# A change to a kernel

A Trainium2 kernel in raw Bass. Each change is traced through the code before it is run; then its result is given, and at the end why.

## The inputs

From the reference program:

~~~python
kernel_name = 'mk_adaln_d1_jaxref_r8_0dc757'
~~~

The reference program's inputs, by name, type and shape:

~~~text
L0_attn_x: float32 [8, 512, 256]
L0_attn_w_in: float32 [1280, 256]
L0_attn_w_out: float32 [256, 256]
L0_ffn_w_gate_up: float32 [2048, 256]
L0_ffn_w_proj: float32 [256, 1024]
L0_c: float32 [8, 256]
L0_wmod: float32 [256, 1536]
~~~

## The kernel

This version passes the check below. Parts that the changes do not touch are left out, as marked.

~~~python
import numpy as np
import concourse.bass as bass
from concourse import mybir
from contextlib import ExitStack
def adaln_attention_ffn_kernel(nc, x, w_in, w_out, w_gate_up, w_proj, c, wmod, gate_rows, out):
    fp32, fp16, bf16, i32 = mybir.dt.float32, mybir.dt.float16, mybir.dt.bfloat16, mybir.dt.int32
    ALU, ACT, AX = mybir.AluOpType, mybir.ActivationFunctionType, mybir.AxisListType
    P = 128
    B, S, D = x.shape
    HID = w_gate_up.shape[0] // 2
    NT = S // P
    NC = D // P
    NM = w_in.shape[0] // P
    NH = HID // P
    HEADS, CHUNK, GROUP = 16, 64, 64
    HD = D // HEADS
# ... lines 17 to 23 left out
    SCALE_MIN = float(np.asarray(1e-8, dtype=mybir.dt.np(bf16)).astype(np.float32))
    TERN_MAX = 1.25
    SIGNS = -0x7FFF8000
# ... lines 27 to 30 left out
    with ctx:
        def sb(name, shape, dt=fp32):
            return ctx.enter_context(nc.sbuf_tensor(name, shape, dt))
        def sem(name):
            return ctx.enter_context(nc.semaphore(name))
        x_all = sb("x_all", [P, B, NT, D])
        ident = sb("ident", [P, P])
        ident16 = sb("ident16", [P, P], bf16)
        ones = sb("ones", [P, P])
# ... lines 40 to 45 left out
        wguT = sb("wguT", [P, NC, 2 * HID], bf16)
        wprojT = sb("wprojT", [P, NH, D], bf16)
        gates = sb("gates", [P, 2, B, D])
        cols_h1 = sb("cols_h1", [P, B, 2 * NC])
        cols_p = sb("cols_p", [P, B, NM])
        cols_f = sb("cols_f", [P, B, 2 * NC + 3])
        one_col = sb("one_col", [P, 3])
# ... lines 53 to 65 stand in the diff
        peak_diag = sb("peak_diag", [B, 4, B])
        peaks = sb("peaks", [P, 4, B])
        row_peak = sb("row_peak", [P, NM])
        row_bits = sb("row_bits", [P, NM], i32)
        row_scale = sb("row_scale", [P, NM], i32)
# ... lines 71 to 78 left out
        w_peak = sb("w_peak", [P, 1])
        w_peak1 = sb("w_peak1", [1, 1])
        w_peak_all = sb("w_peak_all", [P, 1])
# ... lines 82 to 85 left out
        xn1 = sb("xn1", [P, NT, D])
        ffn_in = sb("ffn_in", [P, 3, NC * S])
        xn2 = ffn_in[:, 0].rearrange("p (t d) -> p t d", d=D)
        h1 = sb("h1", [P, NC, S])
        h1_hi = sb("h1_hi", [P, NC, S], fp16)
        h1_lo = sb("h1_lo", [P, NC, S], fp16)
# ... lines 92 to 96 left out
        now_f = sb("now_f", [P, 2 * NC + 3])
# ... lines 98 to 109 left out
        QH = P // HD
# ... lines 111 to 120 left out
        hidden_all = sb("hidden_all", [P, 2, 6 * S])
        hid_hl = hidden_all[:, :, :].rearrange("p a b -> p (a b)")[:, 0:8 * S].bitcast(fp16).rearrange(
            "p (m t k c) -> p m t k c", m=NH, t=NT, k=2)
        pick = sb("pick", [P, 2, P])
        late = wraw[:, :].rearrange("p (n s) -> p n s", s=S)
# ... lines 126 to 134 stand in the diff
        mod = early[:, 0:6 * D].rearrange("b (k d) -> b k d", d=D)
        c_sb, c_act = early[:, 6 * D:7 * D], early[:, 7 * D:8 * D]
        gsign, gclamp = ffn_g[0:B, 0:2], ffn_g[0:B, 2:4]
        ring = [ctx.enter_context(nc.psum_tensor(f"ring{n}", [P, S], fp32)) for n in range(4)]
        turn = [ctx.enter_context(nc.psum_tensor(f"turn{n}", [P, S], fp32)) for n in range(NC)]
        rows = [ctx.enter_context(nc.psum_tensor(f"rows{n}", [P, S], fp32)) for n in range(2)]
        c_in, win_in, wout_in = sem("c_in"), sem("win_in"), sem("wout_in")
        wmod_in = [sem(f"wmod_in{n}") for n in range(3)]
# ... lines 143 to 148 stand in the diff
        gates_stored, gates_in = sem("gates_stored"), [sem("ga_in"), sem("gb_in")]
        peak_ok, peaks_ps, cols_ok = sem("peak_ok"), sem("peaks_ps"), sem("cols_ok")
        row_scales, win_scaled = sem("row_scales"), [sem("win_scaled_v"), sem("win_scaled_s")]
# ... lines 152 to 161 stand in the diff
        t1_ps, t2_ps = sem("t1_ps"), sem("t2_ps")
        h1_act, h1_ok, h2_act, h2_ok = sem("h1_act"), sem("h1_ok"), sem("h2_act"), sem("h2_ok")
        proj_ps, proj_read = sem("proj_ps"), sem("proj_read")
        nowp_ok, nowh_ok, nowf_ok = sem("nowp_ok"), sem("nowh_ok"), sem("nowf_ok")
        kv_ok, gated_ok = sem("kv_ok"), sem("gated_ok")
        v_at = sem("v_at")
        qsum_ps, qms_ok, seed_ok, newton, qrs_ok, qrs_ps, q_scaled = (
            sem("qsum_ps"), sem("qms_ok"), sem("seed_ok"), sem("newton"), sem("qrs_ok"), sem("qrs_ps"), sem("q_scaled"))
        qwide_ok = sem("qwide_ok")
        y_ok, wo_ps, x1_ok, wga_ok = sem("y_ok"), sem("wo_ps"), sem("x1_ok"), sem("wga_ok")
        gate_ps, up_ps, silu_ok, hid_ok = sem("gate_ps"), sem("up_ps"), sem("silu_ok"), sem("hid_ok")
        hi_ok, lo_ok = sem("hi_ok"), sem("lo_ok")
# ... lines 174 to 185 stand in the diff
        STEPS = 4
        T2_AT = 6
        QSUM_AT = 0
# ... lines 189 to 196 stand in the diff
            def load_wmod(n):
                sp.dma_start(wmod_sb[:, :, n * S:(n + 1) * S],
                             wmod[:, n * S:(n + 1) * S].rearrange("(n p) m -> p n m", p=P)).then_inc(wmod_in[n], 16)
            sp.dma_start(c_sb[:, :], c).then_inc(c_in, 16)
            sp.dma_start(win[:, :, :], w_in.rearrange("(n p) m -> p n m", p=P)).then_inc(win_in, 16)
            load_wmod(0)
            sp.dma_start(x_all[:, 0], x[0].rearrange("(n p) m -> p n m", p=P)).then_inc(x_in[0], 16)
            load_wmod(1)
# ... lines 205 to 214 stand in the diff
                sp.dma_start(gate_rows[n], gclamp[:, n]).then_inc(gates_stored, 16)
                sp.wait_ge(gates_stored, 16 * (n + 1))
                sp.dma_start(gates[:, n, :, :].rearrange("p b d -> p (b d)"),
                             gate_rows[n].rearrange("b d -> (b d)").partition_broadcast(P)).then_inc(gates_in[n], 16)
            x_rows = out.rearrange("b (n p) m -> b p n m", p=P)
            with sp.Fori(0, B - 1) as b:
                sp.wait_ge(out_ok, b + 1)
                sp.dma_start(x_rows[bass.ds(b, 1)].rearrange("b p n m -> p (b n) m"),
                             x_all[:, bass.ds(b, 1)].rearrange("p b n m -> p (b n) m")).then_inc(stored, 16)
# ... lines 224 to 240 left out
        def _(pool):
# ... lines 242 to 250 left out
            pool.affine_select(out=ident[:, :], in_=ones[:, :], compare_op=ALU.is_equal, fill=0.0, base=0,
                               pattern=[[-1, P]], channel_multiplier=1).then_inc(ident_ok, 1)
            pool.affine_select(out=head_sum[:, :], in_=ones[:, 0:QH], compare_op=ALU.is_ge, fill=0.0,
                               base=0, pattern=[[-HD, QH]], channel_multiplier=1).then_inc(sel_ok, 1)
# ... lines 255 to 260 stand in the diff
                                   ALU.pow).then_inc(ln_rstd[k], 1)
            def query_norm(b):
                pool.wait_ge(seed_ok, b + 1)
                n0 = b * 3 * STEPS
                pool.tensor_tensor(q_rs[:, :].bitcast(i32), seed[:, :], seed_add[:, :].to_broadcast([P, QN]), ALU.add).then_inc(newton, 1)
                for k in range(3):
                    at = n0 + 1 + k * STEPS
                    pool.wait_ge(newton, at)
# ... lines 269 to 293 left out
            def clamp_gate(n):
                done = 4 * n
# ... lines 296 to 300 left out
                pool.wait_ge(gc_steps, done + 2)
                pool.tensor_tensor(gclamp[:, n], g, gsign[:, n], ALU.mult).then_inc(gc_steps, 1)
                pool.wait_ge(gc_steps, done + 3)
                pool.tensor_scalar(gclamp[:, n], gclamp[:, n], 1.0, GATE_MIN, ALU.mult, ALU.max).then_inc(gc_steps, 1)
                pool.wait_ge(gc_steps, done + 4)
                pool.tensor_tensor(gclamp[:, n], gclamp[:, n], gsign[:, n], ALU.mult).then_inc(gc_ok, 1)
            inverse_std(0, 0)
            clamp_gate(0)
# ... lines 309 to 318 stand in the diff
            hidden_rs(0)
            with pool.Fori(2, B - 1) as i:
# ... lines 321 to 325 left out
        def _(act):
# ... lines 327 to 329 left out
            for kind in WIN_ORDER:
                m = 2 * kind + 1
                act.activation(win[:, m, :], win[:, m, :], ACT.Copy,
                               scale=row_scale[:, m:m + 1].bitcast(fp32)).then_inc(win_scaled[1], 1)
            def mod_rows(n):
                act.wait_ge(mod_ps, n + 1)
                act.activation(mod[:, 2 * n:2 * n + 2, :].rearrange("b k d -> b (k d)"), mod_bank[n][0:B, :],
                               ACT.Copy).then_inc(mod_ok, 1)
            def win_high(j):
                kind = WIN_ORDER[j]
                act.wait_ge(win_ps, j + 1)
# ... lines 341 to 354 stand in the diff
                act.activation(hh_hi[:, h], turn[h][:, :], ACT.Identity, bias=now[:, NC + h:NC + h + 1],
                               scale=now[:, h:h + 1]).then_inc(done, 1)
            def take(now, table, b, done):
                act.activation(now[:, :], row_of(table, b), ACT.Copy).then_inc(done, 1)
            def modulate1(b):
                if not isinstance(b, int) or b > 0:
                    take(now_h1, cols_h1, b, nowh_ok)
                    act.wait_ge(nowh_ok, b)
# ... lines 363 to 369 stand in the diff
                act.wait_ge(nowp_ok, b + 1)
                for n, m in enumerate(ORDER):
                    kind, h = m // NC, m % NC
                    act.wait_ge(proj_ps, b * NM + n + 1)
                    src, scale = ring[n % 4][:, :], now_p[:, m:m + 1]
                    if kind == A:
                        ins = act.activation(decay[:, h], src, ACT.Tanh, bias=one_col[:, 0:1], scale=scale)
                    elif kind == K:
                        ins = act.activation(kv[:, h], src, ACT.Tanh, scale=scale)
                    elif kind == V:
                        ins = act.activation(v_t[:, h], src, ACT.Copy, scale=scale)
                    elif kind == G:
                        ins = act.activation(gate[:, h], src, ACT.Tanh, scale=scale)
                    else:
# ... lines 384 to 389 stand in the diff
                            act.wait_ge(t2_ps, f + 1)
                        modulate_half(n - T2_AT + 1, h2, h2_hi, now_f, h2_act)
            def query_ms(b):
                act.wait_ge(qsum_ps, b + 1)
                act.activation(q_nms[:, :], rows[0][:, 0:QN], ACT.Identity, bias=one_col[:, 2:3], scale=-0.5 / HD)
                act.activation(q_ms[:, :], rows[0][:, 0:QN], ACT.Identity, bias=one_col[:, 1:2],
                               scale=1.0 / HD).then_inc(qms_ok, 1)
            def query_widen(b):
                act.wait_ge(qrs_ok, b + 1)
                act.activation(q_rs_wide[:, :].rearrange("p (q e) -> p q e", e=HD),
                               q_rs[:, :].unsqueeze(2).to_broadcast([P, QN, HD]), ACT.Copy).then_inc(qwide_ok, 1)
            def silu(f, m):
                act.wait_ge(gate_ps, f * NH + m + 1)
                act.activation(silu_g[:, m % 2], ring[2 * ((m + 1) % 2)][:, :], ACT.Silu,
                               scale=now_f[:, 2 * NC:2 * NC + 1]).then_inc(silu_ok, 1)
            def high(f, m):
# ... lines 406 to 430 stand in the diff
                        query_ms(b)
                    if m == WIDEN_AT and b is not None:
                        query_widen(b)
                high(f, NH - 1)
                if following is not None:
                    modulate1(following)
                if not isinstance(f, int) or f < B - 1:
                    act.wait_ge(hid_ok, (f + 1) * NH)
                    act.wait_ge(hms_ok, f + 1)
                    take(now_f, cols_f, f + 1, nowf_ok)
            mod_rows(0)
            for j in range(5):
                win_high(j)
# ... lines 444 to 476 stand in the diff
            projections(B - 1, B - 2)
            ffn(B - 2, B - 1)
            act.wait_ge(nowf_ok, B)
# ... lines 480 to 483 left out
        def _(dve):
            own = [0]
            def link(ins):
                own[0] += 1
                ins.then_inc(v_setup, 1)
                dve.wait_ge(v_setup, own[0])
# ... lines 490 to 546 left out
            def normalise(k, b, dst, tiles=range(NT), after=0, signal=False):
                dve.wait_ge(ln_rstd[k], b + 1 + after)
                for t in tiles:
                    ins = dve.tensor_scalar(dst[:, t], x_of(b)[:, t], meanvar[:, k, t, 0:1], rstd[:, k, t:t + 1],
                                            ALU.subtract, ALU.mult)
                if signal or tiles[-1] == NT - 1:
                    ins.then_inc(ln_xn[k], 1)
            def low_parts(n, hh, hh_hi, hh_lo, act_done, done, halves=range(NC)):
                for h in halves:
                    dve.wait_ge(act_done, (n * NC + h + 1) * 2)
                    dve.tensor_tensor(hh_lo[:, h], hh[:, h], hh_hi[:, h], ALU.subtract).then_inc(done, 1)
            def recurrence_prefix(b):
                for h in range(NC):
                    dve.wait_ge(proj_read, b * NM + h + 1)
                    dve.tensor_scalar(decay[:, h], decay[:, h], 0.5, 0.5, ALU.mult, ALU.add).then_inc(v_at, 1)
                    dve.wait_ge(v_at, b * V_AT + 4 * h + 1)
                    dve.tensor_scalar(decay[:, h], decay[:, h], 0.6, 0.9995, ALU.max, ALU.min).then_inc(v_at, 1)
                    dve.wait_ge(v_at, b * V_AT + 4 * h + 2)
                    dve.tensor_scalar(restart[:, h, 0:S:CHUNK], decay[:, h, 0:S:CHUNK], 1.0 / GUARD, None,
                                      ALU.mult).then_inc(v_at, 1)
                    dve.wait_ge(v_at, b * V_AT + 4 * h + 3)
                    dve.tensor_tensor_scan(prefix[:, h], decay[:, h], restart[:, h], 0.0, ALU.mult, ALU.max).then_inc(v_at, 1)
            def recurrence(b):
                for h in range(NC):
                    dve.wait_ge(proj_read, b * NM + 5 + h)
                    dve.tensor_tensor(kv[:, h], kv[:, h], v_t[:, h], ALU.mult).then_inc(kv_ok, 1)
                for h in range(NC):
                    dve.wait_ge(kv_ok, b * NC + h + 1)
                    if h == 0:
                        dve.wait_ge(v_at, b * V_AT + 4 * NC)
                    dve.scalar_tensor_tensor(kv[:, h], prefix[:, h], 1.0, kv[:, h], ALU.min, ALU.mult).then_inc(v_at, 1)
                for h in range(NC):
                    dve.wait_ge(v_at, b * V_AT + 4 * NC + h + 1)
                    dve.tensor_tensor_scan(memory[:, h], decay[:, h], kv[:, h], 0.0, ALU.mult, ALU.add).then_inc(v_at, 1)
            def query_seed(b):
                dve.wait_ge(qms_ok, b + 1)
                dve.tensor_scalar(seed[:, :], q_ms[:, :].bitcast(i32), 1, -1, ALU.logical_shift_right,
                                  ALU.bitwise_xor).then_inc(seed_ok, 1)
# ... lines 585 to 610 left out
            def first_residual(b, halves=range(2)):
                for n in halves:
                    dve.wait_ge(wo_ps, b * 2 + n + 1)
                    xs = x_of(b)[:, 2 * n:2 * n + 2]
                    dve.tensor_tensor(xs, xs, ring[2 + n][:, :].rearrange("p (t d) -> p t d", d=D),
                                      ALU.add).then_inc(x1_ok, 1)
            def second_ln(b):
                dve.wait_ge(x1_ok, 2 * b + 2)
                dve.memset(tick[0:1, 0:1], 0.0)
                ln_statistics(1, b)
# ... lines 621 to 667 left out
            def win_low(j):
                kind = WIN_ORDER[j]
                at = slice(2 * kind * P, 2 * (kind + 1) * P)
                dve.wait_ge(winhi_ok, j + 1)
                dve.tensor_tensor(win_lo[:, :, at].rearrange("p c (m k) -> p m c k", k=P),
                                  win_bank[j][:, :].rearrange("p (m c k) -> p m c k", c=NC, k=P),
                                  win_hi[:, :, at].rearrange("p c (m k) -> p m c k", k=P),
                                  ALU.subtract).then_inc(winlo_ok, 1)
            for j in range(3):
                win_low(j)
# ... lines 678 to 702 stand in the diff
                    if m == 0 and b is not None:
                        query_seed(b)
                    if 1 <= m <= NC and b is not None:
# ... lines 706 to 718 stand in the diff
                        normalise(0, following, xn1, range(XN_TILES))
                low(f, NH - 1)
                if following is not None:
                    normalise(0, following, xn1, range(XN_TILES, NT))
            def step(b, f, last=False):
# ... lines 724 to 734 left out
                if not last:
                    hidden_squares(f)
                    low_parts(b + 1, h1, h1_hi, h1_lo, h1_act, h1_ok)
# ... lines 738 to 747 stand in the diff
                link(dve.tensor_scalar(bound[:, 2], bound[:, 2], 2.0 ** -14, None, ALU.max))
                link(dve.tensor_scalar(bound_bits[:, 2], bound[:, 2].bitcast(i32), EXP_MASK, None, ALU.bitwise_and))
                exp_to_scale(pow2[:, 2], bound_bits[:, 2], 6)
                sG = pow2[:, 2].bitcast(fp32)
                link(dve.tensor_tensor(hid_scale[:, :], sG, sG, ALU.mult))
                link(dve.tensor_tensor(hid_scale2[:, :], hid_scale[:, :], hid_scale[:, :], ALU.mult))
# ... lines 754 to 804 stand in the diff
            query_scale(1)
            combine(1)
            hidden_squares(0)
            low_parts(2, h1, h1_hi, h1_lo, h1_act, h1_ok)
# ... lines 809 to 841 left out
        def _(pe):
# ... lines 843 to 861 left out
            def turn_modulation(n):
                pe.wait_ge(peak_ok, n + 1)
                for i, k in enumerate(((SA, CA), (SB, CB))[n]):
                    for h in range(NC):
                        at = (2 * i + h) * B
# ... lines 867 to 870 left out
            def turn_tokens(src, done, tiles=range(NT)):
                for h in range(NC):
                    for t in tiles:
                        mm = pe.transpose(turn[h][:, t * P:(t + 1) * P], src[:, t, h * P:(h + 1) * P], ident[:, :])
                if tiles[-1] == NT - 1:
                    mm.then_inc(done, 1)
            def ln_turn1(b):
                pe.wait_ge(ln_xn[0], b + 1)
                turn_tokens(xn1, t1_ps)
# ... lines 880 to 886 stand in the diff
                    if f is None and n != 9:
                        pe.wait_ge(winlo_ok, n + 1 if n < 4 else 5 if n == 8 else 4)
                    if n == T2_AT and f is not None:
                        ln_turn2(f)
                    if n >= 4:
                        pe.wait_ge(proj_read, b * NM + n - 3)
                    elif n >= 2 and f is not None:
                        pe.wait_ge(x1_ok, f * 2 + n - 1)
                    k = 0
                    for h in range(NC):
                        if n == 0:
                            pe.wait_ge(h1_ok, b * NC + h + 1)
                        w_hi, w_lo = win_hi[:, h, m * P:(m + 1) * P], win_lo[:, h, m * P:(m + 1) * P]
                        for w, r in ((w_hi, h1_hi), (w_hi, h1_lo), (w_lo, h1_hi)):
# ... lines 901 to 906 stand in the diff
                    for h in range(NC):
                        at = (j * NC + h) * QH
                        mm = pe.matmul(rows[0][:, at:at + QH], q_sq[:, h, j * P:(j + 1) * P], head_sum[:, :],
                                       start=True, stop=True)
                mm.then_inc(qsum_ps, 1)
            def query_spread(b):
                pe.wait_ge(qwide_ok, b + 1)
                for h in range(NC):
                    for j in range(NT):
                        at = (j * NC + h) * P
                        mm = pe.transpose(turn[h][:, j * P:(j + 1) * P], q_rs_wide[:, at:at + P], ident[:, :])
# ... lines 918 to 952 left out
            def down(f, tiles):
                for t in tiles:
                    n = t // 2
                    k = 0
                    for m in range(NH):
                        if t == 0 and m in (0, NH - 2, NH - 1):
                            done = max(m + 1, NH - 2)
                            pe.wait_ge(lo_ok, f * NH + done)
                        for part in range(2):
                            mm = pe.matmul(rows[n][:, (t % 2) * D:(t % 2 + 1) * D],
                                           hid_hl[:, m, t, part], wprojT[:, m, :],
# ... lines 964 to 985 stand in the diff
                pe.wait_ge(q_scaled, b * NC + NC)
                ln_turn1(b + 1)
# ... lines 988 to 994 stand in the diff
            turn_modulation(0)
            for j in range(2, 4):
                turn_win(j)
            pe.wait_ge(mod_ok, 1)
            turn_win(4)
            ln_turn1(0)
# ... lines 1001 to 1046 stand in the diff
                project(b, b - 1)
                for m in range(NH):
                    gate_up(b - 1, m, b)
# ... lines 1050 to 1075 left out
def kernel(**inputs):
# ... lines 1077 to 1082 left out
    for name in _INS:
        a = _np.ascontiguousarray(inputs[name])
        arrays[f"in_{name}_dram"] = a
        args.append(nc.dram_tensor(f"in_{name}_dram", a.shape, _mybir.dt.from_np(a.dtype), kind="ExternalInput").ap())
    args.append(nc.dram_tensor("gate_rows_dram", (2, 8, 256), _mybir.dt.float32, kind="Internal").ap())
    for i, (shape, dtype) in enumerate(_OUTS):
        dt = _mybir.dt.from_np(_np.dtype(dtype))
        args.append(nc.dram_tensor(f"out_{i}_dram", shape, dt, kind="ExternalOutput").ap())
# ... lines 1091 to 1093 left out
~~~

## The check

Each version is built for the chip and then run in the instruction-level simulator with its race detector on. The run must end, and the outputs must be finite and agree with the reference within bounds. A version can fail by a data race, a semaphore race, a deadlock, NaN or inf, wrong values, a read of memory that it has not written, or a refusal by the build. The simulator fills memory that was never written with NaN and refuses most reads of bytes that still belong to an earlier tile. The race detector takes semaphore waits and drains, with what follows from them, as order. Queue order serves between TensorE's matmuls and transposes, except in the row-tile case below; on another engine it does not order a compute instruction's write after an earlier compute instruction's read, whatever the distance. It also counts as data races, when nothing orders them, two engines on one PSUM bank and 32-partition quadrant, reads included; two matmuls from different row tiles of one tiling mode into one bank and quadrant; and two Pool instructions in which different Q7 cores both read or both write the same 16 partitions, the cores being counted from each operand's start partition. A wait on an engine's compute instruction covers its earlier compute instructions. Most reads of SBUF or PSUM bytes last written under another tensor's name are refused, padding included.

## Change 1, to the kernel above

~~~diff
--- before.py
+++ after.py
@@ -53,13 +53,10 @@
         tick = sb("tick", [1, 2])
         newton_add = sb("newton_add", [P, 1])
         wout = wprojT[:, 0:4, :].rearrange("p m d -> p (m d)").bitcast(fp32).rearrange("p (c d) -> p c d", d=D)
-        NG_U, NG_P = 2 * HID // P * D // GROUP, D // P * HID // GROUP
         WU, WP = 2 * HID // P * D, D // P * HID
+        WUNIT = 2 * S
         wraw = sb("wraw", [P, WU + WP])
-        wmag = wraw[:, 0:WU // 2].bitcast(bf16)
-        wtern = [wraw[:, at:at + WU // 8].bitcast(bf16) for at in (3 * WU // 4, 7 * WU // 8, WU)]
-        gsum = sb("gsum", [P, NG_U + NG_P])
-        gscale = sb("gscale", [P, NG_U + NG_P], bf16)
+        block_mean = sb("block_mean", [P, P], bf16)
         cT = sb("cT", [P, NC, B])
         modT = sb("modT", [P, 8, B])
         peak = sb("peak", [B, 4])
@@ -126,9 +123,21 @@
         hid = late[:, 0:NH]
         silu_g = late[:, NH:NH + 2]
         hid_ms, hid_rs = late[:, NH + 3, 0:NT], late[:, NH + 3, NT:2 * NT]
-        wb = hidden_all[:, 0].bitcast(bf16)
-        wtern.append(hidden_all[:, 1, 3 * S:4 * S].bitcast(bf16))
-        wtern_p = hidden_all[:, 1, 4 * S:].bitcast(bf16)
+        w_bf = hidden_all[:, 0].bitcast(bf16)
+        UNITS = (0, 2, 1, 3, 4, 5)
+        def unit_spaces(u):
+            n = UNITS[u]
+            if n < 4:
+                return [wraw[:, n * WUNIT + k * S:n * WUNIT + (k + 1) * S].bitcast(bf16) for k in range(2)]
+            return [wraw[:, WU + k * HID + (n - 4) * S:WU + k * HID + (n - 3) * S].bitcast(bf16) for k in range(2)]
+        wide = [unit_spaces(u) for u in range(6)]
+        wmag, wscale = [part[0] for part in wide], [part[1] for part in wide]
+        def unit_target(u, k):
+            n = UNITS[u]
+            if n < 4:
+                return wguT[:, k, 4 * n * P:4 * (n + 1) * P]
+            first = 4 * (n - 4) + 2 * k
+            return wprojT[:, first:first + 2, :].rearrange("p t d -> p (t d)")
         wmod_sb = ffn_in[:, :, :].rearrange("p a b -> p (a b)").rearrange("p (n m) -> p n m", m=6 * D)
         win = recur[:, :, :].rearrange("p a b -> p (a b)")[:, 0:NM * D].rearrange("p (m d) -> p m d", d=D)
         early = hidden_all[0:B, 1]
@@ -143,6 +152,7 @@
         wu_in, wp_in = sem("wu_in"), sem("wp_in")
         x_in = [sem(f"x_in{b}") for b in range(B)]
         stored = sem("stored")
+        blocks_ok = sem("blocks_ok")
         ident_ok, consts_ok, sel_ok = sem("ident_ok"), sem("consts_ok"), sem("sel_ok")
         c_silu, cT_ps, cT_ok, mod_ps, mod_ok = sem("c_silu"), sem("cT_ps"), sem("cT_ok"), sem("mod_ps"), sem("mod_ok")
         gc_ok = sem("gc_ok")
@@ -152,10 +162,11 @@
         win_ps, winhi_ok, winlo_ok = sem("win_ps"), sem("winhi_ok"), sem("winlo_ok")
         wout_ps, woutT_ok = sem("wout_ps"), sem("woutT_ok")
         v_setup = sem("v_setup")
-        wbu_ok, wbp_ok, tern_ok = sem("wbu_ok"), sem("wbp_ok"), sem("tern_ok")
-        gscale_ok, doubled_ok, scale_spread = sem("gscale_ok"), sem("doubled_ok"), sem("scale_spread")
-        gc_steps, large_p = sem("gc_steps"), sem("large_p")
-        wT_ps, wT_ok = sem("wT_ps"), sem("wT_ok")
+        gc_steps = sem("gc_steps")
+        wraw_ps, wbf_ok, wmag_ok = sem("wraw_ps"), sem("wbf_ok"), sem("wmag_ok")
+        wmean_ps, wscale_ok = sem("wmean_ps"), sem("wscale_ok")
+        tern_ok, wsum_ps, wT_ok = sem("tern_ok"), sem("wsum_ps"), sem("wT_ok")
+        scales_ps = sem("scales_ps")
         wpk_ok, wpk_ps = sem("wpk_ok"), sem("wpk_ps")
         ln_own, ln_agg, ln_stats, ln_rstd, ln_xn = (
             [sem(f"{name}{k + 1}") for k in range(2)] for name in ("ln_own", "ln_agg", "ln_stats", "ln_rstd", "ln_xn"))
@@ -174,12 +185,6 @@
         h2_last = sem("h2_last")
         gram_ps, hms_ok, hrs_ok = sem("gram_ps"), sem("hms_ok"), sem("hrs_ok")
         down_ps, f_scaled, out_ok, last_out = sem("down_ps"), sem("f_scaled"), sem("out_ok"), sem("last_out")
-        NQ = NG_U // 4
-        QUARTERS = (0, 2, 1, 3)
-        def groups(w, first, count):
-            return w[:, first * GROUP:(first + count) * GROUP].rearrange("p (g e) -> p g e", e=GROUP)
-        def weights(first, count):
-            return slice(first * GROUP, (first + count) * GROUP)
         WIN_ORDER = (A, K, V, G, Q)
         win_bank = ring[0:4] + rows[0:1]
         mod_bank = (rows[0], rows[1], rows[1])
@@ -189,8 +194,7 @@
         XN_AT, XN_TILES = 5, 2
         WIDEN_AT = 6
         GW_AT = 4
-        WU_AT, WP_AT, LN_AT = 2, 5, 2
-        WEIGHT_BANKS = QUARTERS + (4, 5)
+        LN_AT = 2
         block = ctx.enter_context(nc.Block())
         @block.sync
         def _(sp):
@@ -205,10 +209,11 @@
             load_wmod(2)
             sp.dma_start(wraw[:, 0:WU].rearrange("p (n m) -> p n m", m=D),
                          w_gate_up.rearrange("(n p) m -> p n m", p=P)).then_inc(wu_in, 16)
+            sp.dma_start(x_all[:, 1], x[1].rearrange("(n p) m -> p n m", p=P)).then_inc(x_in[1], 16)
             sp.dma_start(wraw[:, WU:].rearrange("p (n m) -> p n m", m=HID),
                          w_proj.rearrange("(n p) m -> p n m", p=P)).then_inc(wp_in, 16)
             sp.dma_start(wout[:, :, :], w_out.rearrange("(n p) m -> p n m", p=P)).then_inc(wout_in, 16)
-            for b in range(1, B):
+            for b in range(2, B):
                 sp.dma_start(x_all[:, b], x[b].rearrange("(n p) m -> p n m", p=P)).then_inc(x_in[b], 16)
             for n in range(2):
                 sp.wait_ge(gc_ok, n + 1)
@@ -255,6 +260,13 @@
             pool.wait_ge(sel_ok, 1)
             pool.affine_select(out=head_sum[:, :], in_=head_sum[:, :], compare_op=ALU.is_ge, fill=0.0,
                                base=HD - 1, pattern=[[HD, QH]], channel_multiplier=-1).then_inc(sel_ok, 1)
+            pool.wait_ge(sel_ok, 2)
+            pool.memset(block_mean[:, :], 0.0).then_inc(blocks_ok, 1)
+            for g in range(P // GROUP):
+                at = slice(g * GROUP, (g + 1) * GROUP)
+                pool.wait_ge(blocks_ok, g + 1)
+                pool.memset(block_mean[at, at], 0.5 / GROUP).then_inc(blocks_ok, 1)
+            pool.wait_ge(blocks_ok, 3)
             def inverse_std(k, b, tiles=slice(0, NT)):
                 pool.wait_ge(ln_stats[k], b + 1)
                 pool.tensor_tensor(rstd[:, k, tiles], var_eps[:, k, tiles], half_neg[:, tiles],
@@ -309,10 +321,6 @@
             inverse_std(0, 1)
             query_norm(0)
             clamp_gate(1)
-            mag_p = wtern_p[:, :].rearrange("p (g e) -> p g e", e=GROUP)
-            pool.wait_ge(large_p, 1)
-            pool.tensor_tensor(mag_p, mag_p, gscale[:, NG_U:].unsqueeze(2).to_broadcast([P, NG_P, GROUP]),
-                               ALU.mult).then_inc(large_p, 1)
             inverse_std(1, 0)
             query_norm(1)
             inverse_std(0, 2)
@@ -341,14 +349,23 @@
                 act.activation(win_hi[:, :, 2 * kind * P:2 * (kind + 1) * P].rearrange("p c (m k) -> p m c k", k=P),
                                win_bank[j][:, :].rearrange("p (m c k) -> p m c k", c=NC, k=P),
                                ACT.Copy).then_inc(winhi_ok, 1)
-            def round_weights(dst, src, done):
-                act.activation(dst, src, ACT.Copy).then_inc(done, 1)
-            def doubled(dst, w):
-                act.activation(dst, wb[:, w], ACT.Abs, scale=2.0).then_inc(doubled_ok, 1)
-            def spread_scales(q):
-                act.activation(wtern[q].rearrange("p (g e) -> p g e", e=GROUP),
-                               gscale[:, q * NQ:(q + 1) * NQ].unsqueeze(2).to_broadcast([P, NQ, GROUP]),
-                               ACT.Copy).then_inc(scale_spread, 1)
+            def round_unit(u, banks):
+                act.wait_ge(wraw_ps, u + 1)
+                for k in range(2):
+                    act.activation(w_bf[:, u * WUNIT + k * S:u * WUNIT + (k + 1) * S], banks[k][:, :],
+                                   ACT.Copy).then_inc(wbf_ok, 1)
+                act.wait_ge(wbf_ok, 2 * u + 2)
+                act.activation(wmag[u], w_bf[:, u * WUNIT:(u + 1) * WUNIT], ACT.Abs, scale=2.0).then_inc(wmag_ok, 1)
+            def scale_unit(u, banks):
+                act.wait_ge(wmean_ps, u + 1)
+                for k in range(2):
+                    ins = act.activation(wscale[u][:, k * S:(k + 1) * S], banks[k][:, :], ACT.Copy)
+                ins.then_inc(wscale_ok, 1)
+            def store_unit(u):
+                act.wait_ge(wsum_ps, u + 1)
+                for k in range(2):
+                    ins = act.activation(unit_target(u, k), rows[k][:, :], ACT.Copy)
+                ins.then_inc(wT_ok, 1)
             def modulate_half(h, hh, hh_hi, now, done):
                 act.activation(hh[:, h], turn[h][:, :], ACT.Identity, bias=now[:, NC + h:NC + h + 1],
                                scale=now[:, h:h + 1]).then_inc(done, 1)
@@ -363,7 +380,7 @@
                 act.wait_ge(t1_ps, b + 1)
                 for h in range(NC):
                     modulate_half(h, h1, h1_hi, now_h1, h1_act)
-            def projections(b, f=None):
+            def projections(b, f=None, between=None):
                 if isinstance(b, int) and b == 0:
                     act.wait_ge(cols_ok, 2)
                 take(now_p, cols_p, b, nowp_ok)
@@ -384,6 +401,8 @@
                         act.activation(q_sq[:, h], src, ACT.Square, scale=scale)
                         ins = act.activation(q_t[:, h], src, ACT.Copy, scale=scale)
                     ins.then_inc(proj_read, 1)
+                    if between is not None:
+                        between(n)
                     if f is not None and T2_AT - 1 <= n < T2_AT - 1 + NC:
                         if n == T2_AT - 1:
                             act.wait_ge(nowf_ok, f + 1)
@@ -406,25 +425,9 @@
                 act.wait_ge(hid_ok, f * NH + m + 1)
                 act.activation(hid_hl[:, m, :, 0], hid[:, m].rearrange("p (t c) -> p t c", c=P),
                                ACT.Copy).then_inc(hi_ok, 1)
-            def weight_banks(n0, n1):
-                for i in range(n0, n1):
-                    n = WEIGHT_BANKS[i]
-                    act.wait_ge(wT_ps, i + 1)
-                    src = rows[i % 2][:, :].bitcast(bf16).rearrange("p (t k) -> p t k", k=P)
-                    if n < 4:
-                        dst = wguT[:, :, 4 * n * P:4 * (n + 1) * P].rearrange("p c (t k) -> p t c k", k=P)
-                        src = src.rearrange("p (t c) k -> p t c k", c=NC)
-                    else:
-                        dst = wprojT[:, 4 * (n - 4):4 * (n - 3), :].rearrange("p t (c k) -> p t c k", k=P)
-                        src = src.rearrange("p (t c) k -> p t c k", c=NC)
-                    act.activation(dst, src, ACT.Copy).then_inc(wT_ok, 1)
-            def ffn(f, b=None, following=None, first=False):
+            def ffn(f, b=None, following=None):
                 for m in range(NH):
                     silu(f, m)
-                    if first and m == WU_AT:
-                        weight_banks(2, 4)
-                    if first and m == WP_AT:
-                        weight_banks(4, 6)
                     if m >= 1:
                         high(f, m - 1)
                     if m == QSUM_AT and b is not None:
@@ -444,33 +447,47 @@
             act.wait_ge(cols_ok, 1)
             modulate1(0)
             mod_rows(1)
-            act.wait_ge(wu_in, 16)
-            for n in range(2):
-                w = weights(2 * n * NQ, 2 * NQ)
-                round_weights(wb[:, w], wraw[:, w], wbu_ok)
-            projections(0)
+            def first_units(n):
+                if n == 3:
+                    round_unit(0, rows)
+                elif n == 6:
+                    round_unit(1, rows)
+            def later_units(n):
+                if n == 0:
+                    store_unit(0)
+                elif n == 1:
+                    store_unit(1)
+                elif n == 2:
+                    round_unit(4, rows)
+                elif n == 3:
+                    scale_unit(4, rows)
+                elif n == 4:
+                    round_unit(5, rows)
+                elif n == 5:
+                    scale_unit(5, rows)
+                    act.wait_ge(cols_ok, 2 + NC + 1)
+                    take(now_f, cols_f, 0, nowf_ok)
+                elif n == 7:
+                    store_unit(2)
+                elif n == 8:
+                    store_unit(3)
+            projections(0, between=first_units)
             mod_rows(2)
-            act.wait_ge(wp_in, 16)
-            round_weights(wb[:, WU:], wraw[:, WU:], wbp_ok)
-            act.wait_ge(wbp_ok, 1)
-            act.wait_ge(gscale_ok, 4)
             query_ms(0)
-            doubled(wmag[:, weights(QUARTERS[0] * NQ, NQ)], weights(QUARTERS[0] * NQ, NQ))
-            modulate1(1)
-            spread_scales(QUARTERS[0])
+            scale_unit(0, ring[2:4])
+            scale_unit(1, ring[0:2])
+            round_unit(2, ring[2:4])
             act.wait_ge(wout_ps, 1)
             act.activation(woutT[:, :, :].rearrange("p c m -> p (c m)"), ring[0][:, :], ACT.Copy, scale=0.5).then_inc(woutT_ok, 1)
+            scale_unit(2, rows)
             query_widen(0)
-            for q in QUARTERS[1:]:
-                doubled(wmag[:, weights(q * NQ, NQ)], weights(q * NQ, NQ))
-                spread_scales(q)
-            doubled(wtern_p[:, :], slice(WU, WU + WP))
-            weight_banks(0, 1)
-            act.wait_ge(cols_ok, 2 + NC + 1)
-            take(now_f, cols_f, 0, nowf_ok)
-            projections(1, 0)
-            weight_banks(1, 2)
-            ffn(0, 1, 2, first=True)
+            modulate1(1)
+            round_unit(3, ring[2:4])
+            scale_unit(3, ring[0:2])
+            projections(1, 0, between=later_units)
+            store_unit(4)
+            store_unit(5)
+            ffn(0, 1, 2)
             with act.Fori(2, B - 1) as i:
                 projections(i, i - 1)
                 ffn(i - 1, i, i + 1)
@@ -678,25 +695,15 @@
             low_parts(0, h1, h1_hi, h1_lo, h1_act, h1_ok)
             for j in range(3, 5):
                 win_low(j)
-            def group_scales(first, count):
-                g = slice(first, first + count)
-                link(dve.tensor_reduce(gsum[:, g], groups(wb, first, count), AX.X, ALU.add, apply_absolute_value=True))
-                link(dve.tensor_scalar(gscale[:, g], gsum[:, g], 1.0 / GROUP, None, ALU.mult))
-                dve.tensor_scalar(gscale[:, g], gscale[:, g], SCALE_MIN, None, ALU.max).then_inc(gscale_ok, 1)
-            def signed_ternary(mag, w, dst):
-                link(dve.scalar_tensor_tensor(mag.bitcast(i32), wb[:, w].bitcast(i32), SIGNS, mag.bitcast(i32),
+            def ternary(u):
+                w, mag, scl = w_bf[:, u * WUNIT:(u + 1) * WUNIT], wmag[u], wscale[u]
+                dve.wait_ge(wscale_ok, u + 1)
+                link(dve.tensor_scalar(scl, scl, SCALE_MIN, None, ALU.max))
+                link(dve.tensor_tensor(mag, mag, scl, ALU.is_gt))
+                link(dve.tensor_tensor(mag, mag, scl, ALU.mult))
+                link(dve.scalar_tensor_tensor(mag.bitcast(i32), w.bitcast(i32), SIGNS, mag.bitcast(i32),
                                               ALU.bitwise_and, ALU.bitwise_or))
-                link(dve.tensor_tensor(mag, mag, wb[:, w], ALU.subtract))
-                dve.tensor_tensor(dst, mag, wb[:, w], ALU.add).then_inc(tern_ok, 1)
-            def ternary_quarter(i):
-                q = QUARTERS[i]
-                w = weights(q * NQ, NQ)
-                dve.wait_ge(doubled_ok, i + 1)
-                dve.wait_ge(scale_spread, i + 1)
-                link(dve.tensor_tensor(wmag[:, w], wmag[:, w], wtern[q], ALU.is_gt))
-                link(dve.tensor_tensor(wmag[:, w], wmag[:, w], wtern[q], ALU.mult))
-                signed_ternary(wmag[:, w], w, wtern[q])
-                dve.wait_ge(tern_ok, i + 1)
+                dve.tensor_tensor(mag, mag, w, ALU.subtract).then_inc(tern_ok, 1)
             def ffn_tiles(f, b=None, following=None, first=False):
                 for m in range(NH):
                     hidden(f, m)
@@ -706,13 +713,8 @@
                         gate_half(b, m - 1)
                     if m == GW_AT and b is not None:
                         gate_weights(b)
-                    if first and m == 0:
-                        ternary_quarter(3)
                     if first and m == LN_AT:
                         first_ln(following)
-                    if first and m == WP_AT - 2:
-                        dve.wait_ge(large_p, 2)
-                        signed_ternary(wtern_p[:, :], slice(WU, WU + WP), wtern_p[:, :])
                     if m >= 1:
                         low(f, m - 1)
                     if following is not None and m == XN_AT:
@@ -738,10 +740,10 @@
                     scale_ffn(f)
             def scale_peak():
                 dve.wait_ge(wpk_ps, 1)
-                dve.tensor_reduce(w_peak1[:, :], rows[0][0:1, 128:256], AX.X, ALU.max).then_inc(wpk_ok, 1)
+                dve.tensor_reduce(w_peak1[:, :], turn[0][0:1, 128:256], AX.X, ALU.max).then_inc(wpk_ok, 1)
             def hidden_powers():
                 dve.wait_ge(wpk_ps, 2)
-                dve.tensor_copy(w_peak_all[:, :], rows[0][:, 256:257]).then_inc(wpk_ok, 1)
+                dve.tensor_copy(w_peak_all[:, :], turn[0][:, 256:257]).then_inc(wpk_ok, 1)
                 dve.wait_ge(wpk_ok, 3)
                 link(dve.tensor_tensor(bound[:, 2], peaks[:, 2], peaks[:, 3], ALU.add))
                 link(dve.tensor_scalar(bound[:, 2], bound[:, 2], w_peak_all[:, 0:1], N_LN * N_LN * TERN_MAX, ALU.mult, ALU.mult))
@@ -754,51 +756,44 @@
                 dve.tensor_copy(cols_f[:, :, 2 * NC], u2)
                 dve.tensor_tensor(cols_f[:, :, 2 * NC + 1], u2, hid_scale[:, :], ALU.mult)
                 dve.tensor_scalar(cols_f[:, :, 2 * NC + 2], hid_scale2[:, :], RMS_EPS, None, ALU.mult).then_inc(cols_ok, 1)
-            for n in range(2):
-                dve.wait_ge(wbu_ok, n + 1)
-                for q in range(2 * n, 2 * n + 2):
-                    group_scales(q * NQ, NQ)
-            dve.wait_ge(gscale_ok, 4)
-            dve.tensor_reduce(w_peak[:, :], gscale[:, 0:NG_U], AX.X, ALU.max).then_inc(wpk_ok, 1)
+            def peak_of_scales():
+                dve.wait_ge(scales_ps, 1)
+                dve.tensor_reduce(w_peak[:, :], turn[0][:, 0:64], AX.X, ALU.max).then_inc(wpk_ok, 1)
+            recurrence_prefix(0)
+            recurrence(0)
             dve.wait_ge(x_in[1], 16)
             first_ln(1)
-            recurrence_prefix(0)
-            normalise(0, 1, xn1)
-            recurrence(0)
-            query_seed(0)
             for h in range(NC):
                 gate_half(0, h)
+            normalise(0, 1, xn1)
+            query_seed(0)
+            ternary(0)
             dve.wait_ge(mod_ok, 3)
             modulation_peaks(1)
-            dve.wait_ge(wbp_ok, 1)
-            group_scales(NG_U, NG_P)
-            low_parts(1, h1, h1_hi, h1_lo, h1_act, h1_ok)
+            ternary(1)
             modulation_powers(1)
             for h in range(NC):
                 dve.tensor_tensor(cols_f[:, :, h], modT[:, 6 + h], s2, ALU.mult)
                 dve.tensor_tensor(cols_f[:, :, NC + h], modT[:, 4 + h], s2, ALU.mult).then_inc(cols_ok, 1)
-            scale_peak()
+            low_parts(1, h1, h1_hi, h1_lo, h1_act, h1_ok)
             query_scale(0)
             dve.wait_ge(gates_in[0], 16)
             dve.wait_ge(woutT_ok, 1)
             gate_weights(0)
             combine(0)
-            ternary_quarter(0)
-            first_residual(0, (0,))
-            mag_p = wtern_p[:, :].rearrange("p (g e) -> p g e", e=GROUP)
-            dve.wait_ge(gscale_ok, 5)
-            dve.wait_ge(doubled_ok, 5)
-            dve.tensor_tensor(mag_p, mag_p, gscale[:, NG_U:].unsqueeze(2).to_broadcast([P, NG_P, GROUP]),
-                              ALU.is_gt).then_inc(large_p, 1)
-            first_residual(0, (1,))
+            ternary(2)
+            first_residual(0)
+            second_ln(0)
+            ternary(3)
+            normalise(1, 0, xn2)
+            peak_of_scales()
+            recurrence_prefix(1)
+            scale_peak()
             hidden_powers()
-            second_ln(0)
-            recurrence_prefix(1)
-            normalise(1, 0, xn2)
-            ternary_quarter(1)
+            ternary(4)
             low_parts(0, h2, h2_hi, h2_lo, h2_act, h2_ok)
+            ternary(5)
             recurrence(1)
-            ternary_quarter(2)
             for b in range(2, B):
                 dve.wait_ge(x_in[b], 16)
             ffn_tiles(0, 1, 2, first=True)
@@ -880,7 +875,7 @@
             def ln_turn2(b):
                 pe.wait_ge(ln_xn[1], b + 1)
                 turn_tokens(xn2, t2_ps)
-            def project(b, f=None, sums=True):
+            def project(b, f=None, sums=True, between=None):
                 if sums:
                     pe.wait_ge(hms_ok, b - 1)
                 for n, m in enumerate(ORDER):
@@ -901,6 +896,8 @@
                             mm = pe.matmul(ring[n % 4][:, :], w, r[:, h, :], start=(k == 0), stop=(k == 5))
                             k += 1
                     mm.then_inc(proj_ps, 1)
+                    if between is not None:
+                        between(n)
             def query_sums(b):
                 pe.wait_ge(proj_read, b * NM + NM)
                 for j in range(NT):
@@ -964,22 +961,37 @@
                                            start=(k == 0), stop=(k == 2 * NH - 1))
                             k += 1
                     mm.then_inc(down_ps, 1)
-            def turn_weights(n0, n1):
-                for i in range(n0, n1):
-                    n = WEIGHT_BANKS[i]
-                    pe.wait_ge(tern_ok, min(i, 4) + 1)
-                    if i >= 2:
-                        pe.wait_ge(wT_ok, i - 1)
-                    dst = rows[i % 2][:, :].bitcast(bf16)
-                    for k in range(8):
-                        t, h = k // 2, k % 2
+            def turn_unit(u, banks):
+                n = UNITS[u]
+                pe.wait_ge(wu_in if n < 4 else wp_in, 16)
+                for k in range(2):
+                    for j in range(4):
                         if n < 4:
-                            src = wtern[n][:, t * D + h * P:t * D + (h + 1) * P]
+                            at = n * WUNIT + j * D + k * P
                         else:
-                            hidden_tile = 4 * (n - 4) + t
-                            src = wp_t[:, h, hidden_tile * P:(hidden_tile + 1) * P]
-                        mm = pe.transpose(dst[:, k * P:(k + 1) * P], src, ident16[:, :])
-                    mm.then_inc(wT_ps, 1)
+                            at = WU + (j % 2) * HID + (4 * (n - 4) + 2 * k + j // 2) * P
+                        mm = pe.transpose(banks[k][:, j * P:(j + 1) * P], wraw[:, at:at + P], ident[:, :])
+                mm.then_inc(wraw_ps, 1)
+            def mean_unit(u, banks):
+                pe.wait_ge(wmag_ok, u + 1)
+                for k in range(2):
+                    mm = pe.matmul(banks[k][:, :], block_mean[:, :], wmag[u][:, k * S:(k + 1) * S], start=True, stop=True)
+                mm.then_inc(wmean_ps, 1)
+            def sum_unit(u):
+                pe.wait_ge(tern_ok, u + 1)
+                for k in range(2):
+                    pe.matmul(rows[k][:, :], ident16[:, :], w_bf[:, u * WUNIT + k * S:u * WUNIT + (k + 1) * S],
+                              start=True, stop=False)
+                    mm = pe.matmul(rows[k][:, :], ident16[:, :], wmag[u][:, k * S:(k + 1) * S], start=False, stop=True)
+                mm.then_inc(wsum_ps, 1)
+            def gather_scales():
+                pe.wait_ge(tern_ok, 4)
+                for u in range(4):
+                    for j in range(8):
+                        at = (u * 8 + j) * 2
+                        mm = pe.matmul(turn[0][:, at:at + 2], wscale[u][:, j * P:(j + 1) * P], ident16[:, 0:P:GROUP],
+                                       start=True, stop=True)
+                mm.then_inc(scales_ps, 1)
             def ffn_out(f, b):
                 query_spread(b)
                 down(f, (0, 1))
@@ -988,7 +1000,6 @@
                 square_sums(0)
                 square_sums(1)
                 down(f, (2, 3))
-            wp_t = wtern_p[:, :].rearrange("p (n m) -> p n m", m=HID)
             modulation(0)
             for j in range(2):
                 turn_win(j)
@@ -1001,46 +1012,82 @@
             pe.wait_ge(cols_ok, 1)
             modulation(1)
             pe.wait_ge(sel_ok, 2)
-            project(0, sums=False)
+            def first_units(n):
+                if n == 2:
+                    turn_unit(0, rows)
+                elif n == 5:
+                    pe.wait_ge(wmag_ok, 1)
+                    turn_unit(1, rows)
+            def later_units(n):
+                if n == 0:
+                    pe.wait_ge(wT_ok, 1)
+                    sum_unit(1)
+                elif n == 1:
+                    pe.wait_ge(wT_ok, 2)
+                    turn_unit(4, rows)
+                elif n == 2:
+                    mean_unit(4, rows)
+                elif n == 3:
+                    pe.wait_ge(wscale_ok, 5)
+                    turn_unit(5, rows)
+                    gather_scales()
+                elif n == 4:
+                    mean_unit(5, rows)
+                    pe.wait_ge(wpk_ok, 1)
+                    pe.transpose(turn[0][0:1, 128:256], w_peak[:, :], ident[:, :]).then_inc(wpk_ps, 1)
+                elif n == 5:
+                    pe.wait_ge(wpk_ok, 2)
+                    pe.matmul(turn[0][:, 256:257], ones[0:1, :], w_peak1[:, :], start=True, stop=True).then_inc(wpk_ps, 1)
+                    pe.wait_ge(wpk_ok, 3)
+                elif n == 6:
+                    pe.wait_ge(wscale_ok, 6)
+                    sum_unit(2)
+                elif n == 7:
+                    pe.wait_ge(wT_ok, 3)
+                    sum_unit(3)
+            pe.wait_ge(blocks_ok, 3)
             pe.wait_ge(mod_ok, 2)
+            project(0, sums=False, between=first_units)
+            pe.wait_ge(wmag_ok, 2)
             modulation(2)
+            pe.wait_ge(proj_read, 8)
+            mean_unit(0, ring[2:4])
             query_sums(0)
-            ln_turn1(1)
+            mean_unit(1, ring[0:2])
+            pe.wait_ge(wscale_ok, 1)
+            turn_unit(2, ring[2:4])
+            pe.wait_ge(wscale_ok, 2)
             pe.wait_ge(wout_in, 16)
             for h in range(NC):
                 for m in range(NC):
                     mm = pe.transpose(ring[0][:, h * D + m * P:h * D + (m + 1) * P], wout[:, m, h * P:(h + 1) * P],
                                       ident[:, :])
             mm.then_inc(wout_ps, 1)
+            pe.wait_ge(qms_ok, 1)
             pe.wait_ge(mod_ok, 3)
+            mean_unit(2, rows)
+            ln_turn1(1)
+            turn_unit(3, ring[2:4])
+            pe.wait_ge(wscale_ok, 3)
             turn_modulation(1)
-            pe.wait_ge(qms_ok, 1)
-            pe.wait_ge(wpk_ok, 1)
-            pe.transpose(rows[0][0:1, 128:256], w_peak[:, :], ident[:, :]).then_inc(wpk_ps, 1)
             pe.wait_ge(h1_act, 2 * NC * 2)
             query_spread(0)
-            pe.wait_ge(wpk_ok, 2)
-            pe.matmul(rows[0][:, 256:257], ones[0:1, :], w_peak1[:, :], start=True, stop=True).then_inc(wpk_ps, 1)
             pe.wait_ge(woutT_ok, 1)
+            mean_unit(3, ring[0:2])
             output_projection(0)
-            pe.wait_ge(wpk_ok, 3)
             pe.wait_ge(cols_ok, 2 + NC)
-            turn_weights(0, 1)
-            project(1, 0, sums=False)
-            turn_weights(1, 2)
-            pe.wait_ge(wT_ok, 2)
+            sum_unit(0)
+            pe.wait_ge(wscale_ok, 4)
+            project(1, 0, sums=False, between=later_units)
+            pe.wait_ge(wT_ok, 4)
+            sum_unit(4)
+            pe.wait_ge(wT_ok, 5)
+            sum_unit(5)
+            pe.wait_ge(wT_ok, 6)
             for m in range(NH):
                 gate_up(0, m, 1)
                 if m == QSUM_AT:
                     query_sums(1)
-                if m == WU_AT:
-                    pe.wait_ge(qms_ok, 2)
-                    turn_weights(2, 4)
-                if m == 3:
-                    pe.wait_ge(wT_ok, 4)
-                if m == WP_AT:
-                    turn_weights(4, 6)
-            pe.wait_ge(wT_ok, 6)
             ffn_out(0, 1)
             output_projection(1)
             def attend_and_expand(b):
~~~

### Trace

1. The hunks, in order.
 - Buffers: `gsum`, `gscale` and the `wtern` views go; `block_mean` [P,P] bf16 comes. `w_bf` is `hidden_all[:, 0]`; `wmag[u]`, `wscale[u]` are bf16 views over `wraw`; `unit_target` points into `wguT` or `wprojT`.
 - Semaphores: `blocks_ok, wraw_ps, wbf_ok, wmag_ok, wmean_ps, wscale_ok, wsum_ps, scales_ps` come; `wbu_ok, wbp_ok, gscale_ok, doubled_ok, scale_spread, large_p, wT_ps` go.
 - SP: x[1] loads before `w_proj`. Pool: three memsets replace the `large_p` product.
 - ACT: `round_unit`, `scale_unit`, `store_unit`. DVE: `ternary(u)`, peaks in `turn[0]`. PE: `turn_unit`, `mean_unit`, `sum_unit`, `gather_scales`, each interleaved with `project`.

2. Sizes. S = 512 (one bank, NT = 4), D = 256, NC = 2, HID = 1024 (NH = 8): WU = 16·256 = 4096, WP = 2048, WUNIT = 1024. `hidden_all[:, 0]` is 3072 fp32, hence 6144 bf16 = 6 units. Unit n<4 takes fp32 columns n·1024 to n·1024+1023: two halves of 512 fp32, each 1024 bf16. Units 4, 5 take WU+k·1024+(n-4)·512. All fit.

3. Does `wmag[u]` overwrite raw weights still to be read? For n<4, `turn_unit` reads `n*WUNIT+j*256+k*128`, inside its own unit. For n=4 it reads WU+(j%2)·1024+(2k+j//2)·128, columns 0..511 of both rows: exactly its two spaces. ACT's `wmag` write follows `wraw_ps >= u+1`. Closed.

4. Math. Transposed raw, bank k, holds block columns by tile j. `block_mean` is 0.5/64 on two 64-blocks; times 2|w| this gives the group mean on every partition of the block. `wmag > scl`, times scl, sign OR, minus w; then PE adds w. mag = 2|w| against the mean means |w| > mean/2. This matches the former rule. Layouts: n<4 bank k column j·128 gives wguT[:, k, (4n+j)·128]; that is `unit_target`. For `wprojT`, bank k, j: hidden tile 4(n-4)+2k+j//2, column half j%2; target tile first..first+1, D wide. It fits.
 SIGNS = -0x7FFF8000 = 0x80008000, both bf16 sign bits.
 One doubt is the subtraction's bf16 rounding: t−w rounded, then added to w in fp32 and rounded to bf16. The old code formed `mag - wb` in bf16 as well, then added into bf16. Same numbers.

5. `w_bf` bf16 matmul against `ident16`: both bf16. `block_mean` × bf16 `wmag`: both bf16. `gather_scales`: stationary wscale slice [P,128], moving `ident16[:, 0:P:GROUP]` [P,2]: output [128,2]; column is the partition-0 or -64 scale, so 64 columns give all gate-up scales. The DVE max over `turn[0][:, 0:64]` is the old w_peak. SCALE_MIN was applied in place, as wanted.

6. Pool. memset of all, then block 0 on partitions 0–63 and block 1 on 64–127, with waits `blocks_ok` 1 and 2. PE waits `blocks_ok 3`. Closed.

7. First phase banks. ACT order: `modulate1(0)`, `mod_rows(1)`, `projections(0, between=first_units)`, `mod_rows(2)`. `modulation(n)` bodies are not shown; `mod_bank` = rows0, rows1, rows1. PE waits `mod_ok 2` before `project(0)`. After n=2 PE runs `turn_unit(0, rows)`. Rows[0] also served `win_bank[4]`, read by `win_high(4)` and DVE `win_low(4)`. Is the latter covered? project n=8 waits `winlo_ok 5`, but `turn_unit(0)` at n=2 comes earlier. At n=2 the wait is `winlo_ok >= 3`. But `project` also waits `h1_ok` at n=0 for both halves: `low_parts(0,...)` on DVE precedes `for j in range(3,5): win_low(j)`. So `winlo_ok 5` is not implied by `h1_ok`. At n=3 the wait becomes 4, after the unit. Is there another path?

8. Paths from `win_low(4)` on DVE to PE before n=2's unit: `mod_ok 2` is ACT `mod_rows(1)`, which waits `mod_ps 2`. PE's `modulation(1)` writes `mod_bank[1]` = rows[1], after `cols_ok 1`, itself posted by DVE code before (left out, and before `low_parts(0)`, because `modulate1(0)` needs it). `wu_in`, `ident_ok`, `sel_ok`, `blocks_ok` are not DVE's. `proj_ps` n=0..2 only waits `h1_ok` and `winlo_ok` 1, 2, 3. ACT's waits in `projections(0)` ahead of its passes: `cols_ok 2`, `nowp_ok`. Is `cols_ok 2` posted by DVE after `win_low(4)`? Lines between hold no such post: the printed DVE run is `low_parts(0)`, `win_low(3)`, `win_low(4)`, then definitions, then `recurrence_prefix(0)`. `cols_ok` 2 must be posted before, in left-out lines 628–677 or earlier.

9. PE's own wait on ACT does not help either: `proj_read` is first awaited at n=4. So `turn_unit(0, rows)`, writing rows[0] with `start` transposes, is ordered after PE's `turn_win(4)` and, through `mod_ok 2`, after ACT's `win_high(4)`; but not after DVE's read. `win_low(4)` reads `win_bank[4]` = `ring[0:4] + rows[0:1]` element 4 = rows[0]. This corrects the hope in step 8 that some other wait covers it.
 The old order was safe on these lines: rows[0] was next written by `query_sums(0)`, after `project` n=8 had awaited `winlo_ok 5`. The unit now sits six passes earlier. The body of `modulation` is left out; its printed neighbours (`cols_ok 1`, `mod_ok`) give it no printed reason to wait for `winlo_ok`.
 PE write against VectorE read of one bank and quadrant, without order. The Trainium skill's PSUM page calls for a semaphore guard by bank and quadrant for exactly such a pair.

10. Remaining places. At n=5 `turn_unit(1, rows)` waits `wmag_ok 1`, which follows ACT's bank reads. `modulation(2)` into rows[1] waits `wmag_ok 2`. `mean_unit(0, ring[2:4])` waits `proj_read 8`, covering n=6, 7 in ring 2, 3. `mean_unit(1, ring[0:2])` follows `query_sums`, which awaits `proj_read` 10. `wscale_ok 1` guards reuse of ring[2:4]; `wscale_ok 2` guards ring[0] for `wout`.

11. `mean_unit(2, rows)` awaits `qms_ok 1` (rows[0]) and `mod_ok 3` (rows[1]). `turn_unit(3, ring[2:4])` needs unit 2's rounding read; `mean_unit(2)` waited `wmag_ok 3`. `turn_modulation(1)` waits `wscale_ok 3`. `mean_unit(3, ring[0:2])` follows `woutT_ok`; `output_projection(0)` writes ring[2], ring[3] after `wmag_ok 4`. `project(1)` awaits `wscale_ok 4`.

12. `later_units`: `sum_unit(0)` before, store at n=0, `sum_unit(1)` after `wT_ok 1`, `turn_unit(4)` after `wT_ok 2`. PE at n=1 waits for ACT's `store_unit(1)`, in ACT's n=1 slot, needing `proj_ps` 2 only, already issued. `turn_unit(5)` at n=3 waits `wscale_ok 5`, ACT's n=3 slot, `proj_ps` 4 issued. PE at n=4 waits `wpk_ok 1`: DVE `peak_of_scales` follows `normalise(1, 0, xn2)` and `scales_ps`, with no later PE work. `turn[0]` at n=3 needs `query_spread` consumed: DVE's `tern_ok 4` comes after `query_scale(0)`. `wpk_ok 3` comes before `ln_turn2` at n=6. No cycle shows.

13. Weighing. The one fault is at PE's first `turn_unit(0, rows)` after `project(0)` n=2: only `winlo_ok 3` is known while DVE's `win_low(4)` reads rows[0]. It precedes every other new access, and a detector that works from waits should report it whatever the timing. The residual doubt is the unseen `modulation` body. The forecast is a data race on PSUM bank rows[0].

Verdict before the run: it fails with a data race (chance of passing: 14 in 100).

### Result

The version failed with a data race.

~~~text
PsumBankConflict: PSUM bank conflict (core 0): PE WRITE(rows0) and the earlier DVE READ(rows0) both use PSUM bank 6, partitions 0-31, and nothing orders them: the earlier instruction is DVE instruction #54 and engine PE is only synchronized with DVE instructions through #52.
Prior Instruction I-890 : DVE TensorTensor wait:S[winhi_ok]>=5 out=[dt.float16@win_lo_set:[[2560, 128], [128, 2], [1280, 2], [1, 128]]] in=[dt.float32@rows0_set:[[512, 128], [1, 512]], dt.float16@win_hi_set:[[2560, 128], [128, 2], [1280, 2], [1, 128]]] op=AluOpType.subtract  update:S[winlo_ok]++1
Current Instruction I-1876 :  PE Matmult wait:S[wu_in]>=16 out=[dt.float32@rows0_set:[[512, 128], [1, 128]]] in=[dt.float32@ident_set:[[128, 128], [1, 128]], dt.float32@wraw_set:[[6144, 128], [1, 128]]] start_tensor_calc=True stop_tensor_calc=True is_transpose=True tile_size=(128, 128) tile_position=(0, 0) 
~~~

## Trying a fix

Step 9 found it: I-1876 is the first transpose of `turn_unit(0, rows)`, writing `rows0`; I-890 is `win_low(4)`, still reading it. Its increment is `winlo_ok` 5, which PE must await before the unit, not first at pass 8.

~~~diff
--- before.py
+++ after.py
@@ -1015,4 +1015,5 @@
             def first_units(n):
                 if n == 2:
+                    pe.wait_ge(winlo_ok, 5)
                     turn_unit(0, rows)
                 elif n == 5:
~~~

The fifth `winlo_ok` increment belongs to the reported read, so both banks are free before the first transpose. No cycle is added: after the `h1_ok` counts PE already awaited, DVE runs `win_low(3)` and `win_low(4)`, which need only `winhi_ok`, posted by ACT before `modulate1(0)`. The other printed bank reuses recount as guarded. The risk left is a later fault in the large rewrite, hidden so far by this stop or resting on unprinted helpers. Chance of passing: 77 in 100.

The patched version passed the check.

The run confirms that PE's write to `rows[0]` now follows the fifth `winlo_ok` increment, and that the whole patched version passes; it was not run on a chip. The patch cures the fault. The fifth increment frees `rows[0]` alone; on the printed lines `rows[1]` was already free through `mod_ok` 2. The patch gives up the chance for `turn_unit(0, rows)` to start before `win_low(3)` and `win_low(4)` finish; no part of the change is undone. The printed code shows no other place that needs mending.

## Why change 1 failed

The deciding rule stands in the check and in the Trainium skill's PSUM page: engines that share a bank and quadrant must be ordered by semaphore. That page measures a TensorE write overlapping a VectorE read as a hardware error, mostly with wrong data in the reader, so a chip would meet this fault when the two accesses overlap in time. Before the change, the wait at pass n=8 came before the next write of the bank, in `query_sums(0)`.

The trace in hindsight. Steps 7 to 9 decided it and name the exact pair.

Step 12 is false in "needing `proj_ps` 2 only": with b=1 the wait is 10+2=12, and `store_unit(1)` also awaits `wsum_ps` 2, given by the `sum_unit(1)` at n=0; likewise "`proj_ps` 4" is 14.

Step 13 is false in "only `winlo_ok 3` is known", since `h1_ok` 2 is known too, and in "precedes every other new access", since the `block_mean` memsets come first, behind `blocks_ok` 3.

Step 8 miscites "left-out lines 628–677": the gap is lines 621 to 667, and the lines after it print `win_low` and its first loop; this does not touch the verdict.

Steps 8 and 9 rested on left-out lines for `cols_ok` and the `modulation` body; the message settles that neither orders the pair. The pass of the patched version also bears out step 12's finding of no cycle, in the simulator.

To carry over. When a change moves the first reuse of a PSUM bank earlier, list every other engine whose earlier reads or writes use the bank in the same quadrants, and check that by that point, not at a later pass, the new write is ordered after each of them, by a wait of its own or through other waits.
